# A change to a kernel

A Trainium2 kernel in raw Bass. Each change is traced through the code before it is run; then its result is given, and at the end why.

## The inputs

From the reference program:

~~~python
kernel_name = 'mk_adj_resnorm_d2_adj_r2_100cc3'
~~~

The reference program's inputs, by name, type and shape:

~~~text
x: float32 [8, 1024, 64]
adj: float32 [1024, 1024]
L0_gnn_weight: float32 [320, 64]
L0_gnn_bias: float32 [64]
L1_gnn_Wh: float32 [8, 64, 128]
L1_gnn_bh: float32 [8, 128]
L1_gnn_W_out: float32 [1024, 64]
L1_gnn_b_out: float32 [64]
~~~

## The kernel

This version passes the check below. Parts that the changes do not touch are left out, as marked.

~~~python
from contextlib import ExitStack
import concourse.bass as bass
from concourse import mybir
P = 128
ALU = mybir.AluOpType
ACT = mybir.ActivationFunctionType
F32 = mybir.dt.float32
F32R = mybir.dt.float32r
I32 = mybir.dt.int32
AX_X = mybir.AxisListType.X
NEG_INF = -1e16
NEVER = 1e30
LOWEST = -3e38
SLOPE = 0.01
EPS = 1e-5
BANK = 512
class Job:
    def __init__(self, pair, odd, shift=0):
        n = odd + shift
        self.pair = pair + n // 2
        self.odd = n % 2
        self.at = (pair, odd)
    def back(self, n):
        return Job(self.at[0], self.at[1], -n)
    def count(self, each, plus=0):
        return self.pair * (2 * each) + (self.odd * each + plus)
def wait(eng, sem, value):
    if isinstance(value, int) and value <= 0:
        return
    eng.wait_ge(sem, value)
def program(nc, x, adj, w0, b0, wh, bh, wout, bout, out):
    B, N, C = x.shape
    H, _, D = wh.shape
    NT = N // P
    HT = NT // 2
    JOBS1 = B * H
    JOBS = JOBS1 + B
    assert 2 * C == P and D == P and N == 2 * BANK and H % 2 == 0 and B % 2 == 0
    with ExitStack() as ctx:
        def sb(name, shape, dt=F32, to=ctx):
            return to.enter_context(nc.sbuf_tensor(name, shape, dt))
        def sem(name):
            return ctx.enter_context(nc.semaphore(name))
        x1_dram = nc.dram_tensor("x1_scratch", [B, P, NT * C], F32, kind="Internal").ap()
        graph = sb("graph", [P, NT, N])
        x_hi = sb("x_hi", [P, B, N], F32R)
        x_lo = sb("x_lo", [P, B, N], F32R)
        m_table = sb("m_table", [P, H // 2, 2, C], F32R)
        m_now = sb("m_now", [P, P], F32R)
        ident = sb("ident", [P, P])
        dup = sb("dup", [P, C])
        sel = sb("sel", [P, 2, P])
        head_bias = sb("head_bias", [P, H, 2])
        out_bias = sb("out_bias", [P, C])
        general = sb("general", [P, 1], I32)
        prologue(nc, ctx, sem, locals())
        attention(nc, ctx, sem, locals())
def prologue(nc, ctx, sem, env):
    x, adj, w0, b0, wh, bh, bout = (env[k] for k in ("x", "adj", "w0", "b0", "wh", "bh", "bout"))
    B, N, C, H, NT = (env[k] for k in ("B", "N", "C", "H", "NT"))
    graph, x_hi, x_lo, m_table, m_now, ident, dup, sel, head_bias, out_bias, general, x1_dram = (
        env[k] for k in ("graph", "x_hi", "x_lo", "m_table", "m_now", "ident", "dup", "sel", "head_bias",
                         "out_bias", "general", "x1_dram"))
    BC = B * C
    NP = B // 2
    assert B == NT and B == H
    with ExitStack() as tmp:
        def sb(name, shape, dt=F32):
            return tmp.enter_context(nc.sbuf_tensor(name, shape, dt))
        bank = tmp.enter_context(nc.psum_tensor("pro_psum", [P, 8, BANK], F32))
# ... lines 71 to 75 left out
        v_hi = sb("v_hi", [P, NT, BC], F32R)
        v_lo = sb("v_lo", [P, NT, BC], F32R)
# ... lines 78 to 80 left out
        rows = sb("rows", [P, 5, 2 * BC])
        resid, cen, sq = (rows[:, k].rearrange("p (k b c) -> p k b c", k=2, c=C) for k in range(3))
        x1 = rows[:, 3:5].rearrange("p k (b r c) -> p k b r c", r=2, c=C)
        stat = sb("stat", [P, 2, 4, B])
        half = sb("half", [P, B])
        diag = sb("diag", [P, NT])
        lows = sb("lows", [P, NT])
        xt = rows[:, 0:4].rearrange("p b n -> p (b n)").rearrange("p (b n) -> p b n", n=N)
        w_rows = x1[0:C, 1].rearrange("p b k c -> p b (k c)")
        w_t = x1[:, 0]
        diag_tiles = rows[:, 2].rearrange("p (t n) -> p t n", n=P)
        bad = sb("bad", [P, 4])
        bias_rows = sb("bias_rows", [H, P])
        badrow = sb("badrow", [1, 1])
        s_blank = sem("p_blank")
        s_adj = [sem(f"p_adj{t}") for t in range(NT)]
        s_x = [sem(f"p_x_pair{b}") for b in range(NP)]
        s_wk = sem("p_w0")
        s_w = sem("p_weights")
# ... lines 100 to 124 left out
        s_wtr = sem("p_w_turned")
        s_wtc = sem("p_w_turned_copied")
        s_m = sem("p_m")
        s_mhi = sem("p_m_high")
        s_mlo = sem("p_m_low")
        s_mfirst = sem("p_m_first")
        s_bad = sem("p_bad")
        s_badt = sem("p_bad_turned")
        s_setup = sem("p_setup_dve")
        block = tmp.enter_context(nc.Block())
        def adj_banks(t):
            return bank[:, 2 * (t % 2):2 * (t % 2) + 2, :].rearrange("p a (j n) -> p (a j) n", n=P)
        def x1_banks(t):
            return bank[:, 4 + 2 * (t % 2):6 + 2 * (t % 2), :].rearrange("p a (b n) -> p (a b) n", n=P)
        def u_banks(t):
            return bank[:, 4 * (t % 2):4 * (t % 2) + 4, 0:4 * C].rearrange("p b (k n) -> p b k n", k=2)
        m_bank = bank[:, 6, :].rearrange("p (h k c) -> p h k c", k=2, c=C)
        @block.sync
        def _(sp):
            for t in range(NT):
                sp.dma_start(graph[:, t, :], adj[t * P:(t + 1) * P, :]).then_inc(s_adj[t], 16)
            for t in range(NT):
                sp.wait_ge(s_x1, t + 1)
                sp.dma_start(x1_dram.rearrange("b p (t c) -> p t b c", c=C)[:, t], x1[:, t % 2, :, 0]
                             ).then_inc(s_st[t % 2], 16)
            sp.wait_ge(s_mlo, 1)
            sp.dma_start(m_now[:].bitcast(F32), m_table[:, 0].bitcast(F32).rearrange("p k c -> p (k c)")
                         ).then_inc(s_mfirst, 16)
            for k in range(2):
                sp.wait_ge(s_st[k], 16 * (NT // 2))
            sp.wait_ge(s_mfirst, 16)
        @block.scalar
        def _(act):
            for k in range(2):
                act.dma_start(wk[k * C:(k + 1) * C], w0.rearrange("(k c) o -> c k o", c=C)).then_inc(s_wk, 16)
            for b in range(B):
                act.dma_start(x0[:, :, b * C:(b + 1) * C],
                              x[b].rearrange("(t p) c -> p t c", p=P)).then_inc(s_x[b // 2], 16)
            act.dma_start(bias0[:], b0.rearrange("(a c) -> a c", a=1).broadcast_to([P, C])).then_inc(s_w, 16)
            act.dma_start(out_bias[:], bout.rearrange("(a c) -> a c", a=1).broadcast_to([P, C])).then_inc(s_w, 16)
            act.dma_start(w_rows, wh.rearrange("h c d -> c h d")).then_inc(s_w, 16)
            act.dma_start(bias_rows[:], bh).then_inc(s_w, 16)
            for b in range(NP):
                for t in range(2 * b, 2 * b + 2):
                    act.wait_ge(s_tr, t + 1)
                    nc.scalar.activation(adj_hi[:, :, t * P:(t + 1) * P], adj_banks(t), ACT.Copy).then_inc(s_ahi, 1)
                act.wait_ge(s_xtr, b + 1)
                nc.scalar.activation(xt[:, b], bank[:, 4 + 2 * (b % 2):6 + 2 * (b % 2), :].rearrange("p a n -> p (a n)"),
                                     ACT.Copy).then_inc(s_xtc, 1)
            for t in range(NT):
                act.wait_ge(s_u, t + 1)
                nc.scalar.activation(u_hi[:, t].rearrange("p (b n) -> p b n", b=NP), u_banks(t)[:, :, 1],
                                     ACT.Copy).then_inc(s_uc, 1)
            for t in range(NT):
                act.wait_ge(s_av, t + 1)
                nc.scalar.activation(v_hi[:, t], bank[:, t % 2, :], ACT.Copy).then_inc(s_vhi, 1)
            act.wait_ge(s_wtr, 1)
            for k in range(2):
                nc.scalar.activation(w_t[:, :, k, :], bank[:, 4, :].rearrange("p (h c) -> p h c", h=H),
                                     ACT.Copy).then_inc(s_wtc, 1)
            for k, factor in enumerate((1.0, -SLOPE)):
                nc.scalar.activation(head_bias[:, :, k], bank[:, 5, 0:H], ACT.Copy, scale=factor)
            act.wait_ge(s_m, 1)
            nc.scalar.activation(m_table[:], m_bank, ACT.Copy).then_inc(s_mhi, 1)
            def high_part(t):
                act.wait_ge(s_t1, t + 1)
                nc.scalar.activation(x_hi[:, :, t * P:(t + 1) * P], x1_banks(t), ACT.Copy).then_inc(s_hi, 1)
            for t in range(NT):
                if t >= 2:
                    high_part(t - 2)
                act.wait_ge(s_cen, t + 1)
                nc.scalar.activation(sq[:, t % 2], cen[:, t % 2], ACT.Square).then_inc(s_sq, 1)
            high_part(NT - 2)
            high_part(NT - 1)
        @block.gpsimd
        def _(pool):
            nc.gpsimd.memset(ident[:], 0.0)
            nc.gpsimd.memset(wbd[:], 0.0)
            nc.gpsimd.memset(sel[:], 0.0)
            nc.gpsimd.memset(half[:], -0.5).then_inc(s_blank, 1)
            pool.wait_ge(s_blank, 1)
            nc.gpsimd.affine_select(out=ident[:], in_=ident[:], compare_op=ALU.not_equal, fill=1.0, base=0,
                                    pattern=[[-1, P]], channel_multiplier=1).then_inc(s_id, 1)
            pool.wait_ge(s_w, 64)
            for t in range(NT):
                pool.wait_ge(s_ud, t + 1)
                nc.gpsimd.tensor_tensor(x0[:, t].rearrange("p (b c) -> p b c", b=B),
                                        x0[:, t].rearrange("p (b c) -> p b c", b=B),
                                        bias0[:].rearrange("p (a c) -> p a c", a=1).broadcast_to([P, B, C]),
                                        ALU.add).then_inc(s_own, 1)
            for t in range(NT):
                pool.wait_ge(s_sum, t + 1)
                nc.gpsimd.tensor_scalar(stat[:, t % 2, 1], stat[:, t % 2, 0], -1.0 / C, 0.0,
                                        ALU.mult, ALU.add).then_inc(s_lp, 1)
                pool.wait_ge(s_ssq, t + 1)
                nc.gpsimd.tensor_scalar(stat[:, t % 2, 3], stat[:, t % 2, 2], 1.0 / C, EPS,
                                        ALU.mult, ALU.add).then_inc(s_lp, 1)
                pool.wait_ge(s_lp, 3 * t + 2)
                nc.gpsimd.tensor_tensor(stat[:, t % 2, 3], stat[:, t % 2, 3], half[:], ALU.pow).then_inc(s_lp, 1)
        @block.vector
        def _(dve):
            dve.wait_ge(s_id, 1)
            nc.vector.tensor_tensor(dup[:], ident[:, 0:C], ident[:, C:P], ALU.add).then_inc(s_setup, 1)
            dve.wait_ge(s_setup, 1)
            for k in range(2):
                rows = slice(k * C, (k + 1) * C)
                nc.vector.tensor_copy(sel[rows, k, 0:C], dup[rows, :]).then_inc(s_setup, 1)
                nc.vector.tensor_copy(sel[rows, k, C:P], dup[rows, :]).then_inc(s_setup, 1)
            dve.wait_ge(s_wk, 32)
            dve.wait_ge(s_blank, 1)
            diagonal = [slice(k * C, (k + 1) * C) for k in range(2)]
            for k, part in enumerate(diagonal):
                nc.vector.tensor_tensor(wbd[part, 2, k, :], wk[part, 1, :], wk[part, 3, :], ALU.add).then_inc(s_wbd, 1)
                nc.vector.tensor_tensor(wbd[part, 1, k, :], wk[part, 2, :], wk[part, 4, :], ALU.add).then_inc(s_wbd, 1)
            dve.wait_ge(s_wbd, 4)
            for k, part in enumerate(diagonal):
                nc.vector.tensor_tensor(wbd[part, 0, k, :], wk[part, 0, :], wbd[part, 1, k, :],
                                        ALU.subtract).then_inc(s_wbd, 1)
            dve.wait_ge(s_wbd, 6)
            for k, part in enumerate(diagonal):
                nc.vector.tensor_tensor(wbd[part, 1, k, :], wbd[part, 1, k, :], wbd[part, 1, k, :],
                                        ALU.add).then_inc(s_wbd, 1)
            for t in range(NT):
                dve.wait_ge(s_ahi, t + 1)
                nc.vector.tensor_tensor(adj_lo[:, :, t * P:(t + 1) * P], adj_banks(t),
                                        adj_hi[:, :, t * P:(t + 1) * P].bitcast(F32), ALU.subtract).then_inc(s_alo, 1)
            for t in range(NT):
                dve.wait_ge(s_uc, t + 1)
                dst = x0[:, t].rearrange("p (b n) -> p b n", b=NP)
                nc.vector.tensor_tensor(dst, u_banks(t)[:, :, 0], dst, ALU.add)
                nc.vector.tensor_tensor(u_lo[:, t].rearrange("p (b n) -> p b n", b=NP), u_banks(t)[:, :, 1],
                                        u_hi[:, t].bitcast(F32).rearrange("p (b n) -> p b n", b=NP),
                                        ALU.subtract).then_inc(s_ud, 1)
            for t in range(NT):
                nc.vector.tensor_reduce(lows[:, t:t + 1], graph[:, t, :], AX_X, ALU.min).then_inc(s_bad, 1)
                dve.wait_ge(s_vhi, t + 1)
                nc.vector.tensor_tensor(v_lo[:, t], bank[:, t % 2, :], v_hi[:, t].bitcast(F32),
                                        ALU.subtract).then_inc(s_vlo, 1)
            for t in range(NT):
                nc.vector.tensor_tensor(diag_tiles[:, t, :], graph[:, t, t * P:(t + 1) * P], ident[:],
                                        ALU.mult).then_inc(s_bad, 1)
            dve.wait_ge(s_bad, 2 * NT)
            nc.vector.reduce_sum(diag[:], diag_tiles, AX_X).then_inc(s_bad, 1)
# ... lines 268 to 274 left out
            def residual(t):
                dve.wait_ge(s_av, NT + t + 1)
                if t == 0:
                    dve.wait_ge(s_own, NT)
                nc.vector.tensor_tensor(resid[:, t % 2].rearrange("p b c -> p (b c)"), bank[:, t % 2, :], x0[:, t],
                                        ALU.add).then_inc(s_r, 1)
                dve.wait_ge(s_r, t + 1)
                nc.vector.reduce_sum(stat[:, t % 2, 0], resid[:, t % 2], AX_X).then_inc(s_sum, 1)
            def low_part(t):
                dve.wait_ge(s_hi, t + 1)
                nc.vector.tensor_tensor(x_lo[:, :, t * P:(t + 1) * P], x1_banks(t),
                                        x_hi[:, :, t * P:(t + 1) * P].bitcast(F32), ALU.subtract).then_inc(s_lo, 1)
# ... lines 287 to 320 left out
        def _(pe):
# ... lines 322 to 371 left out
            def turn_x1(t):
                pe.wait_ge(s_x1, t + 1)
                if t >= 2:
                    pe.wait_ge(s_lo, t - 1)
                for b in range(B):
                    last = nc.tensor.transpose(x1_banks(t)[:, b, :], x1[:, t % 2, b].rearrange("p k c -> p (k c)"),
                                               ident[:])
                last.then_inc(s_t1, 1)
            for t in range(NT):
# ... lines 381 to 383 left out
                if t == 0:
# ... lines 385 to 389 left out
                    pe.wait_ge(s_bad, 2 * NT + 5)
                    nc.tensor.transpose(bank[0:1, 2, 0:P], bad[:, 3:4], ident[:]).then_inc(s_badt, 1)
                if t >= 2:
                    turn_x1(t - 2)
            turn_x1(NT - 2)
            turn_x1(NT - 1)
def attention(nc, ctx, sem, env):
    wh, wout, out = (env[k] for k in ("wh", "wout", "out"))
    B, N, C, H, D, NT, HT, JOBS1, JOBS = (env[k] for k in ("B", "N", "C", "H", "D", "NT", "HT", "JOBS1", "JOBS"))
    graph, x_hi, x_lo, m_table, m_now, ident, dup, sel, head_bias, out_bias, general, x1_dram = (
        env[k] for k in ("graph", "x_hi", "x_lo", "m_table", "m_now", "ident", "dup", "sel", "head_bias",
                         "out_bias", "general", "x1_dram"))
    def sb(name, shape, dt=F32):
        return ctx.enter_context(nc.sbuf_tensor(name, shape, dt))
    def ps(name, shape):
        return ctx.enter_context(nc.psum_tensor(name, shape, F32))
    scores = ps("scores", [P, 2, N])
    turned = ps("turned", [P, NT, P])
    mixed = ps("mixed", [P, BANK])
    small = ps("small", [P, BANK])
    gated = sb("gated", [P, 2, N])
    prob = sb("prob", [P, 4, N])
    prob_t = sb("prob_t", [P, 2, NT, BANK])
    y_parts = sb("y_parts", [P, 2, N], F32R)
    x_rows = sb("x_rows", [P, 2, NT * C])
    bias_now = sb("bias_now", [P, 2, 2])
    w_now = sb("w_now", [P, 2, D])
    wout_now = sb("wout_now", [P, 2, C])
    recip_b = sb("recip_b", [P, 2, BANK])
    mixed_n = sb("mixed_n", [P, BANK])
    head_neg = sb("head_neg", [P, 2, BANK])
    head_act = sb("head_act", [P, 2, BANK])
    h_acc = sb("h_acc", [P, B, BANK])
    y_raw = sb("y_raw", [P, N])
    row_max = sb("row_max", [P, NT])
    neg_max = sb("neg_max", [P, NT])
    mask_at = sb("mask_at", [P, NT])
# ... lines 427 to 436 left out
    s_shift = sem("shift_ready")
# ... lines 438 to 440 left out
    s_prob_t = sem("prob_t_ready")
    s_mixed = sem("mixed_ready")
    s_recip = sem("recip_ready")
    s_rst = sem("recip_stored")
    s_rbc = [sem(f"recip_spread{a}") for a in range(2)]
    s_norm = sem("mixed_n_ready")
    s_post = sem("post_product_ready")
    s_raw = sem("head_split_ready")
    s_act = sem("head_act_ready")
    s_out1 = sem("wout_product_ready")
    s_acc = sem("h_acc_ready")
    s_zero = sem("h_acc_zeroed")
    s_y = sem("y_product_ready")
# ... lines 454 to 459 left out
    s_hlo = sem("h_low_ready")
# ... lines 461 to 469 left out
    s_wl = [sem(f"w_loaded{k}") for k in range(2)]
# ... lines 471 to 474 left out
    def kind(n):
        return 0 if n < 0 or n >= JOBS else 1 if n < JOBS1 else 2
    def run(eng, body):
        def one(n):
            body(Job(n // 2, n % 2), kind(n + 1), kind(n), kind(n - 1), kind(n - 2))
# ... lines 480 to 491 left out
    def pair_ahead(job):
        return job.odd == 0 and not (isinstance(job.pair, int) and job.pair >= JOBS1 // 2 - 1)
    def own_rows(job):
        return slice(job.odd * C, (job.odd + 1) * C)
    def batch(job, k):
        return job.pair // (H // 2) if k == 1 else (job.pair - JOBS1 // 2) * 2 + job.odd
    def head(job):
        return (job.pair % (H // 2)) * 2 + job.odd
    recip_dram = nc.dram_tensor("recip_scratch", [2, N], F32, kind="Internal").ap()
    block = ctx.enter_context(nc.Block())
    @block.sync
    def _(sp):
        def load_m(pair):
            sp.wait_ge(s_y, pair * 2)
            sp.dma_start(m_now[:].bitcast(F32),
                         m_table[:, pair % (H // 2)].bitcast(F32).rearrange("p k c -> p (k c)")).then_inc(s_m, 16)
        def move_low(job):
            sp.wait_ge(s_ylow, job.count(2, 2))
            other = slice((1 - job.odd) * C, (2 - job.odd) * C)
            sp.dma_start(y_parts[other, job.odd].bitcast(F32), y_raw[own_rows(job), :]).then_inc(s_ylo[job.odd], 16)
        def load_rows(job):
            wait(sp, s_mixed, job.count(2, -2))
            sp.dma_start(x_rows[:, job.odd], x1_dram[batch(job, 1)]).then_inc(s_xr[job.odd], 16)
        def load_weights(job):
            wait(sp, s_out1, job.count(1, -1))
            sp.dma_start(bias_now[:, job.odd], head_bias[:, head(job)]).then_inc(s_wl[job.odd], 16)
            for k in range(2):
                sp.dma_start(w_now[k * C:(k + 1) * C, job.odd], wh[head(job)]).then_inc(s_wl[job.odd], 16)
            sp.dma_start(wout_now[:, job.odd], wout.rearrange("(h d) c -> h d c", h=H)[head(job)]
                         ).then_inc(s_wl[job.odd], 16)
        def spread_recip(job, a):
            row = recip_dram[job.odd, a * BANK:(a + 1) * BANK]
            sp.wait_ge(s_recip, job.count(2, a + 1))
            with nc.allow_non_contiguous_dma(reason="512 numbers"):
                sp.dma_start(row.rearrange("(t p) -> p t", p=P), recip[:, job.odd, a * HT:(a + 1) * HT]
                             ).then_inc(s_rst, 16)
            sp.wait_ge(s_rst, job.count(32, 16 * a + 16))
            sp.dma_start(recip_b[:, a], row.rearrange("(k n) -> k n", k=1).broadcast_to([P, BANK])
                         ).then_inc(s_rbc[a], 16)
        def body(job, nxt, now, bef, bef2):
            if now == 1 and pair_ahead(job):
                load_m(job.pair + 1)
            if now == 1:
                load_rows(job)
            if bef:
                spread_recip(job.back(1), 1)
            if nxt == 1:
                move_low(job.back(-1))
            if now == 1:
                load_weights(job)
            if now:
                spread_recip(job, 0)
            if bef2 == 2:
                j2 = job.back(2)
                b = batch(j2, 2)
                sp.wait_ge(s_fd, j2.count(5, 5 - 5 * JOBS1))
                sp.dma_start(out[b].rearrange("(t p) c -> p t c", p=P), y_out).then_inc(s_store, 16)
            if bef == 2:
                j1 = job.back(1)
                if isinstance(j1.pair, int) and j1.pair == JOBS1 // 2 and j1.odd == 0:
                    sp.wait_ge(s_out1, JOBS1)
                wait(sp, s_fd, j1.count(5, 0 - 5 * JOBS1))
                sp.dma_start(x1_b.rearrange("p t c -> p (t c)"), x1_dram[batch(j1, 2)]).then_inc(s_x1, 16)
        move_low(Job(0, 0))
        run(sp, body)
        sp.wait_ge(s_store, 16 * B)
    @block.tensor
    def _(pe):
        def y_product(pair, a):
            cols = slice(a * BANK, (a + 1) * BANK)
            b = pair // (H // 2)
            nc.tensor.matmul(small[:], m_now[:], x_hi[:, b, cols], start=True, stop=False)
            nc.tensor.matmul(small[:], m_now[:], x_lo[:, b, cols], start=False, stop=True).then_inc(s_y, 1)
        def h_product(job, a):
            b = batch(job, 2)
            pe.wait_ge(s_acc, b * H + H)
            nc.tensor.matmul(small[:], sel[:, a], h_acc[:, b], start=True, stop=True).then_inc(s_h, 1)
        def post_product(job, k, a):
            pe.wait_ge(s_norm, job.count(2, a + 1))
            if k == 1:
                pe.wait_ge(s_wl[job.odd], job.pair * 64 + 64)
                nc.tensor.matmul(small[:], w_now[:, job.odd], mixed_n[:], start=True,
                                 stop=True).then_inc(s_post, 1)
            else:
                for i in range(HT):
                    last = nc.tensor.matmul(small[:, i * C:(i + 1) * C], mixed_n[:, i * P:(i + 1) * P],
                                            dup[:], start=True, stop=True)
                last.then_inc(s_post, 1)
        def post_free(job, k, a):
            if k == 1:
                wait(pe, s_raw, job.count(2, a + 1))
            elif k == 2:
                pe.wait_ge(s_fin, job.count(2, a + 1 - 2 * JOBS1))
        def body(job, nxt, now, bef, bef2):
            j1, j2, jn = job.back(1), job.back(2), job.back(-1)
            def mix(t):
                a, pair = t // HT, t % HT
                if pair == 0:
                    pe.wait_ge(s_prob_t, j1.count(NT, a * HT + HT))
                    wait(pe, s_norm, j1.count(2, a))
                if t == 0:
                    if bef == 1:
# ... lines 594 to 675 left out
    def _(act):
        def y_copy(pair, a):
            act.wait_ge(s_y, pair * 2 + (a + 1))
            nc.scalar.activation(y_raw[:, a * BANK:(a + 1) * BANK], small[:], ACT.Copy).then_inc(s_yraw, 1)
        def y_high(job):
            rows = own_rows(job)
            act.wait_ge(s_yraw, job.pair * 2 + 2)
            nc.scalar.activation(y_parts[rows, job.odd], y_raw[rows, :], ACT.Copy).then_inc(s_yhi, 1)
        def h_high(job, a):
            cols = slice(a * BANK, (a + 1) * BANK)
            act.wait_ge(s_h, job.count(2, a + 1 - 2 * JOBS1))
            wait(act, s_hrow, job.count(1, -JOBS1))
            rows = slice(a * C, (a + 1) * C)
            nc.scalar.activation(h_now[rows, :], small[rows, :], ACT.Copy)
            nc.scalar.activation(y_parts[:, job.odd, cols], small[:], ACT.Copy)
            if isinstance(job.pair, int) and job.pair == JOBS1 // 2 and job.odd == 0:
                act.wait_ge(s_ylo[1], JOBS1 // 2 * 16)
            wait(act, s_hlo, job.count(2, a - 1 - 2 * JOBS1))
            nc.scalar.activation(y_raw[:, cols], small[:], ACT.Copy).then_inc(s_hhi, 1)
        def head_out(job, a):
            act.wait_ge(s_post, job.count(2, a + 1))
            wait(act, s_out1, job.count(1, 0))
            nc.scalar.activation(head_act[:, a], small[:], ACT.Relu, bias=bias_now[:, job.odd, 0:1], scale=1.0)
            nc.scalar.activation(head_neg[:, a], small[:], ACT.Relu, bias=bias_now[:, job.odd, 1:2],
                                 scale=-SLOPE).then_inc(s_raw, 1)
        def body(job, nxt, now, bef, bef2):
            j1, j2, jn = job.back(1), job.back(2), job.back(-1)
            for t in range(NT):
                if (t >= 1 and now) or (t < 1 and bef):
                    act.wait_ge(s_shift, job.count(NT, t))
                    wait(act, s_turned, job.count(NT, t - 4))
                    k = (t - 1) % NT
                    nc.scalar.activation(prob[:, k % 4], gated[:, k % 2], ACT.Exp, bias=neg_max[:, k:k + 1],
                                         scale=1.0).then_inc(s_exp, 1)
                if (t >= 3 and now) or (t < 3 and bef):
                    k = (t - 3) % NT
                    act.wait_ge(s_turned, job.count(NT, t - 2))
                    if k % HT == 0:
                        wait(act, s_mixed, (job if t >= 3 else j1).count(2, k // HT - 1))
                    nc.scalar.activation(prob_t[:, k // HT, :, (k % HT) * P:(k % HT + 1) * P], turned[:],
                                         ACT.Copy).then_inc(s_prob_t, 1)
                if t == 1 and bef2 == 1:
                    head_out(j2, 1)
                if t == 3 and now == 2:
                    act.wait_ge(s_hrow, job.count(1, 1 - JOBS1))
                    act.wait_ge(s_mixed, job.count(2, -2))
                    nc.scalar.activation(x_rows[:, job.odd].rearrange("p (a i c) -> p i a c", a=2, c=C),
                                         small[:].rearrange("p (i a c) -> p i a c", a=2, c=C),
                                         ACT.Copy).then_inc(s_hrc, 1)
                if t == 1 and nxt == 1:
                    y_high(jn)
                if t in (5, 6) and now == 1 and pair_ahead(job):
                    if t == 5:
                        act.wait_ge(s_ylo[1], job.pair * 16 + 16)
                    y_copy(job.pair + 1, t - 5)
                if t in (4, 5) and nxt == 2:
                    h_high(jn, t - 4)
                if t == 7 and bef == 1:
                    head_out(j1, 0)
# ... lines 735 to 739 left out
    def _(pool):
        nc.gpsimd.memset(h_acc[:], 0.0).then_inc(s_zero, 1)
        for k, value in enumerate((-1.0, -0.5, -1.0 / C, 1.0 / C, EPS)):
            nc.gpsimd.memset(consts[:, k], value).then_inc(s_consts, 1)
        pool.wait_ge(s_consts, 5)
        def y_low(job, a, shifts):
            rows, cols = own_rows(job), slice(a * BANK, (a + 1) * BANK)
            pool.wait_ge(s_yhi, job.count(1, 1))
            wait(pool, s_shift, shifts)
            nc.gpsimd.tensor_tensor(y_raw[rows, cols], y_raw[rows, cols], y_parts[rows, job.odd, cols].bitcast(F32),
                                    ALU.subtract).then_inc(s_ylow, 1)
            pool.wait_ge(s_ylow, job.count(2, a + 1))
        def h_low(job, a, shifts):
            cols = slice(a * BANK, (a + 1) * BANK)
            pool.wait_ge(s_hsp, job.count(4, 2 * a + 2 - 4 * JOBS1))
            pool.wait_ge(s_shift, shifts)
            nc.gpsimd.tensor_tensor(y_parts[C:P, job.odd, cols], y_raw[C:P, cols],
                                    y_parts[C:P, job.odd, cols].bitcast(F32), ALU.subtract).then_inc(s_hlo, 1)
            pool.wait_ge(s_hlo, job.count(2, a + 1 - 2 * JOBS1))
        def leaky(job, a):
            pool.wait_ge(s_raw, job.count(2, a + 1))
            nc.gpsimd.tensor_tensor(head_act[:, a], head_act[:, a], head_neg[:, a], ALU.subtract).then_inc(s_act, 1)
        def body(job, nxt, now, bef, bef2):
            j1, j2, jn = job.back(1), job.back(2), job.back(-1)
            for t in range(NT):
                if now:
                    pool.wait_ge(s_gated, job.count(NT, t + 1))
                    nc.gpsimd.tensor_tensor(neg_max[:, t:t + 1], row_max[:, t:t + 1], consts[:, 0, 0:1], ALU.mult)
                    nc.gpsimd.tensor_scalar(mask_at[:, t:t + 1], row_max[:, t:t + 1], 0.0, NEVER, ALU.is_le,
                                            ALU.mult).then_inc(s_shift, 1)
                if t in (2, 3) and nxt == 1:
                    y_low(jn, t - 2, job.count(NT, t + 1))
                if t == 2 and bef2 == 1:
                    leaky(j2, 1)
                if t in (4, 5) and nxt == 2:
                    h_low(jn, t - 4, job.count(NT, t + 1))
                if t == 7 and bef == 1:
                    leaky(j1, 0)
                if bef2 == 2 and t == 3:
                    pool.wait_ge(s_fs, j2.count(2, 1 - 2 * JOBS1))
                    nc.gpsimd.tensor_tensor(stat[:, 1], stat[:, 0], consts[:, 2], ALU.mult).then_inc(s_fp, 1)
                if bef2 == 2 and t == 4:
                    pool.wait_ge(s_fs, j2.count(2, 2 - 2 * JOBS1))
                    nc.gpsimd.tensor_tensor(stat[:, 3], stat[:, 2], consts[:, 3], ALU.mult).then_inc(s_fp, 1)
                    pool.wait_ge(s_fp, j2.count(4, 2 - 4 * JOBS1))
                    nc.gpsimd.tensor_tensor(stat[:, 3], stat[:, 3], consts[:, 4], ALU.add).then_inc(s_fp, 1)
                    pool.wait_ge(s_fp, j2.count(4, 3 - 4 * JOBS1))
                    nc.gpsimd.tensor_tensor(stat[:, 3], stat[:, 3], consts[:, 1], ALU.pow).then_inc(s_fp, 1)
        for a in range(2):
            y_low(Job(0, 0), a, 0)
        run(pool, body)
    @block.vector
    def _(dve):
        def h_parts(job, a):
            cols = slice(a * BANK, (a + 1) * BANK)
            dve.wait_ge(s_hhi, job.count(2, a + 1 - 2 * JOBS1))
            nc.vector.tensor_scalar(x_hi[:, batch(job, 2), cols], y_parts[:, job.odd, cols].bitcast(F32), 1.0, None,
                                    ALU.mult).then_inc(s_hsp, 1)
            nc.vector.tensor_tensor(x_lo[:, batch(job, 2), cols], y_raw[:, cols],
                                    y_parts[:, job.odd, cols].bitcast(F32), ALU.subtract).then_inc(s_hsp, 1)
        def reciprocals(job, a):
            dve.wait_ge(s_prob, job.count(NT, a * HT + HT))
            cols = slice(a * HT, (a + 1) * HT)
            nc.vector.reciprocal(recip[:, job.odd, cols], row_sum[:, job.odd, cols]).then_inc(s_recip, 1)
        def normalise(job, a):
            dve.wait_ge(s_mixed, job.count(2, a + 1))
            dve.wait_ge(s_rbc[a], job.count(16, 16))
            wait(dve, s_post, job.count(2, a))
            nc.vector.tensor_tensor(mixed_n[:], mixed[:], recip_b[:, a], ALU.mult).then_inc(s_norm, 1)
        def accumulate(job):
            dve.wait_ge(s_out1, job.count(1, 1))
            wait(dve, s_acc, job.count(1, 0))
            b = batch(job, 1)
            nc.vector.tensor_tensor(h_acc[:, b], small[:], h_acc[:, b], ALU.add).then_inc(s_acc, 1)
        def final_rows(job, a):
            dve.wait_ge(s_post, job.count(2, a + 1))
            if isinstance(job.pair, int):
                wait(dve, s_fd, job.count(5, 1 - 5 * JOBS1 - 5))
            else:
                dve.wait_ge(s_gated, job.count(NT, 2 * NT))
            nc.vector.tensor_tensor(fin[:, a * HT:(a + 1) * HT, :],
                                    small[:, 0:HT * C].rearrange("p (t c) -> p t c", c=C),
                                    out_bias[:].rearrange("p (a c) -> p a c", a=1).broadcast_to([P, HT, C]),
                                    ALU.add).then_inc(s_fin, 1)
        def spread(row):
            return row.rearrange("p (t c) -> p t c", c=1).broadcast_to([P, NT, C])
        def final_steps(job, part):
# ... lines 827 to 837 left out
            elif part == 1:
                dve.wait_ge(s_fp, n * 4 + 1)
                dve.wait_ge(s_fs, n * 2 + 1)
                nc.vector.tensor_tensor(fin2, fin2, spread(stat[:, 1]), ALU.add).then_inc(s_fd, 1)
                dve.wait_ge(s_fd, n * 5 + 3)
                wait(dve, s_store, n * 16)
                nc.vector.tensor_tensor(y_out, fin2, fin2, ALU.mult).then_inc(s_fd, 1)
                dve.wait_ge(s_fd, n * 5 + 4)
                nc.vector.reduce_sum(stat[:, 2], y_out, AX_X).then_inc(s_fs, 1)
            else:
                dve.wait_ge(s_fp, n * 4 + 4)
                dve.wait_ge(s_fs, n * 2 + 2)
                nc.vector.tensor_tensor(y_out, fin2, spread(stat[:, 3]), ALU.mult).then_inc(s_fd, 1)
        def pipeline(general_graph):
            def body(job, nxt, now, bef, bef2):
                j1, j2, jn = job.back(1), job.back(2), job.back(-1)
                for t in range(NT):
                    if t == 2 and bef:
                        reciprocals(j1, 1)
                    if t == 6 and now:
                        reciprocals(job, 0)
                    if (t >= 2 and now) or (t < 2 and bef):
                        k = (t - 2) % NT
                        dve.wait_ge(s_exp, job.count(NT, t - 1))
                        nc.vector.scalar_tensor_tensor(
                            out=prob[:, k % 4], in0=gated[:, k % 2], scalar=mask_at[:, k:k + 1], in1=prob[:, k % 4],
                            op0=ALU.not_equal, op1=ALU.mult,
                            accum_out=row_sum[:, (job if t >= 2 else j1).odd, k:k + 1]).then_inc(s_prob, 1)
                    if t == 0 and bef2:
                        normalise(j2, 1)
                    if t == 0 and bef2 == 2:
                        final_rows(j2, 0)
                    if t == 2 and bef2 == 2:
                        final_rows(j2, 1)
                    if t == 3 and bef2 == 2:
                        final_steps(j2, 0)
                    if t == (4 if nxt == 2 else 5) and bef2 == 1:
                        accumulate(j2)
                    if t == 4 and bef:
                        normalise(j1, 0)
                    if t == 4 and bef2 == 2:
                        final_steps(j2, 1)
                    if t in (5, 6) and nxt == 2:
                        h_parts(jn, t - 5)
                    if t == 6 and bef2 == 2:
                        final_steps(j2, 2)
                    if now:
                        n = job.count(2 * NT, 2 * t)
                        dve.wait_ge(s_scores, job.count(NT, t + 1))
                        wait(dve, s_prob, job.count(NT, t - 1))
                        nc.vector.memset(idle[:, t:t + 1], 0.0)
                        ins = nc.vector.tensor_tensor_reduce(
                            out=gated[:, t % 2], in0=scores[:, t % 2], in1=graph[:, t], scale=1.0, scalar=LOWEST,
                            op0=ALU.mult, op1=ALU.max, accum_out=row_max[:, t:t + 1])
                        if not general_graph:
                            ins.then_inc(s_gated, 1)
                        else:
                            ins.then_inc(s_gen, 1)
                            dve.wait_ge(s_gen, n + 1)
                            zeros = prob[:, t % 4]
                            nc.vector.tensor_scalar(zeros, gated[:, t % 2], 0.0, NEG_INF, ALU.is_equal,
                                                    ALU.mult).then_inc(s_gen, 1)
                            dve.wait_ge(s_gen, n + 2)
                            nc.vector.memset(idle[:, t:t + 1], 0.0)
                            nc.vector.tensor_tensor_reduce(
                                out=gated[:, t % 2], in0=gated[:, t % 2], in1=zeros, scale=1.0, scalar=LOWEST,
                                op0=ALU.add, op1=ALU.max, accum_out=row_max[:, t:t + 1]).then_inc(s_gated, 1)
# ... lines 905 to 911 left out
_INS = ['x', 'adj', 'L0_gnn_weight', 'L0_gnn_bias', 'L1_gnn_Wh', 'L1_gnn_bh', 'L1_gnn_W_out', 'L1_gnn_b_out']
def kernel(**inputs):
# ... lines 914 to 919 left out
    for name in _INS:
        a = _np.ascontiguousarray(inputs[name])
        arrays[f"in_{name}"] = a
        args.append(nc.dram_tensor(f"in_{name}", a.shape, _mybir.dt.from_np(a.dtype), kind="ExternalInput").ap())
    args.append(nc.dram_tensor("out_0", inputs['x'].shape, _mybir.dt.float32, kind="ExternalOutput").ap())
# ... lines 925 to 928 left out
~~~

## The check

Each version is built for the chip and then run in the instruction-level simulator with its race detector on. The run must end, and the outputs must be finite and agree with the reference within bounds. A version can fail by a data race, a semaphore race, a deadlock, NaN or inf, wrong values, a read of memory that it has not written, or a refusal by the build. The simulator fills memory that was never written with NaN and refuses most reads of bytes that still belong to an earlier tile. The race detector takes semaphore waits and drains, with what follows from them, as order. Queue order serves between TensorE's matmuls and transposes, except in the row-tile case below; on another engine it does not order a compute instruction's write after an earlier compute instruction's read, whatever the distance. It also counts as data races, when nothing orders them, two engines on one PSUM bank and 32-partition quadrant, reads included; two matmuls from different row tiles of one tiling mode into one bank and quadrant; and two Pool instructions in which different Q7 cores both read or both write the same 16 partitions, the cores being counted from each operand's start partition. A wait on an engine's compute instruction covers its earlier compute instructions. Most reads of SBUF or PSUM bytes last written under another tensor's name are refused, padding included.

## Change 1, to the kernel above

~~~diff
--- before.py
+++ after.py
@@ -41,6 +41,7 @@
             return to.enter_context(nc.sbuf_tensor(name, shape, dt))
         def sem(name):
             return ctx.enter_context(nc.semaphore(name))
+        w_dram = nc.dram_tensor("w_scratch", [H, C, 2, D], F32, kind="Internal").ap()
         x1_dram = nc.dram_tensor("x1_scratch", [B, P, NT * C], F32, kind="Internal").ap()
         graph = sb("graph", [P, NT, N])
         x_hi = sb("x_hi", [P, B, N], F32R)
@@ -58,9 +59,9 @@
 def prologue(nc, ctx, sem, env):
     x, adj, w0, b0, wh, bh, bout = (env[k] for k in ("x", "adj", "w0", "b0", "wh", "bh", "bout"))
     B, N, C, H, NT = (env[k] for k in ("B", "N", "C", "H", "NT"))
-    graph, x_hi, x_lo, m_table, m_now, ident, dup, sel, head_bias, out_bias, general, x1_dram = (
+    graph, x_hi, x_lo, m_table, m_now, ident, dup, sel, head_bias, out_bias, general, x1_dram, w_dram = (
         env[k] for k in ("graph", "x_hi", "x_lo", "m_table", "m_now", "ident", "dup", "sel", "head_bias",
-                         "out_bias", "general", "x1_dram"))
+                         "out_bias", "general", "x1_dram", "w_dram"))
     BC = B * C
     NP = B // 2
     assert B == NT and B == H
@@ -87,6 +88,8 @@
         lows = sb("lows", [P, NT])
         xt = rows[:, 0:4].rearrange("p b n -> p (b n)").rearrange("p (b n) -> p b n", n=N)
         w_rows = x1[0:C, 1].rearrange("p b k c -> p b (k c)")
+        w_hi, w_lo = (part[0:C, NT - 2:].rearrange("p t c -> p (t c)").rearrange("p (h d) -> p h d", h=H)
+                      for part in (v_hi, v_lo))
         w_t = x1[:, 0]
         diag_tiles = rows[:, 2].rearrange("p (t n) -> p t n", n=P)
         bad = sb("bad", [P, 4])
@@ -128,9 +131,11 @@
         s_mhi = sem("p_m_high")
         s_mlo = sem("p_m_low")
         s_mfirst = sem("p_m_first")
+        s_whi = sem("p_w_high")
+        s_wlo = sem("p_w_low")
+        s_wst = sem("p_w_parts_stored")
         s_bad = sem("p_bad")
         s_badt = sem("p_bad_turned")
-        s_setup = sem("p_setup_dve")
         block = tmp.enter_context(nc.Block())
         def adj_banks(t):
             return bank[:, 2 * (t % 2):2 * (t % 2) + 2, :].rearrange("p a (j n) -> p (a j) n", n=P)
@@ -143,6 +148,10 @@
         def _(sp):
             for t in range(NT):
                 sp.dma_start(graph[:, t, :], adj[t * P:(t + 1) * P, :]).then_inc(s_adj[t], 16)
+            sp.wait_ge(s_wlo, 1)
+            for k, part in enumerate((w_hi, w_lo)):
+                sp.dma_start(w_dram[:, :, k, :].rearrange("h c d -> c h d"), part.bitcast(F32)).then_inc(s_wst, 16)
+            sp.wait_ge(s_wst, 32)
             for t in range(NT):
                 sp.wait_ge(s_x1, t + 1)
                 sp.dma_start(x1_dram.rearrange("b p (t c) -> p t b c", c=C)[:, t], x1[:, t % 2, :, 0]
@@ -175,8 +184,12 @@
                 act.wait_ge(s_u, t + 1)
                 nc.scalar.activation(u_hi[:, t].rearrange("p (b n) -> p b n", b=NP), u_banks(t)[:, :, 1],
                                      ACT.Copy).then_inc(s_uc, 1)
+            act.wait_ge(s_w, 64)
+            nc.scalar.activation(w_hi, w_rows, ACT.Copy).then_inc(s_whi, 1)
             for t in range(NT):
                 act.wait_ge(s_av, t + 1)
+                if t == NT - 2:
+                    act.wait_ge(s_wst, 32)
                 nc.scalar.activation(v_hi[:, t], bank[:, t % 2, :], ACT.Copy).then_inc(s_vhi, 1)
             act.wait_ge(s_wtr, 1)
             for k in range(2):
@@ -224,12 +237,12 @@
         @block.vector
         def _(dve):
             dve.wait_ge(s_id, 1)
-            nc.vector.tensor_tensor(dup[:], ident[:, 0:C], ident[:, C:P], ALU.add).then_inc(s_setup, 1)
-            dve.wait_ge(s_setup, 1)
+            nc.vector.tensor_tensor(dup[:], ident[:, 0:C], ident[:, C:P], ALU.add)
+            dve.wait_ge(s_blank, 1)
             for k in range(2):
-                rows = slice(k * C, (k + 1) * C)
-                nc.vector.tensor_copy(sel[rows, k, 0:C], dup[rows, :]).then_inc(s_setup, 1)
-                nc.vector.tensor_copy(sel[rows, k, C:P], dup[rows, :]).then_inc(s_setup, 1)
+                part = slice(k * C, (k + 1) * C)
+                for i in range(2):
+                    nc.vector.tensor_tensor(sel[part, k, i * C:(i + 1) * C], ident[part, 0:C], ident[part, C:P], ALU.add)
             dve.wait_ge(s_wk, 32)
             dve.wait_ge(s_blank, 1)
             diagonal = [slice(k * C, (k + 1) * C) for k in range(2)]
@@ -255,6 +268,8 @@
                 nc.vector.tensor_tensor(u_lo[:, t].rearrange("p (b n) -> p b n", b=NP), u_banks(t)[:, :, 1],
                                         u_hi[:, t].bitcast(F32).rearrange("p (b n) -> p b n", b=NP),
                                         ALU.subtract).then_inc(s_ud, 1)
+            dve.wait_ge(s_whi, 1)
+            nc.vector.tensor_tensor(w_lo, w_rows, w_hi.bitcast(F32), ALU.subtract).then_inc(s_wlo, 1)
             for t in range(NT):
                 nc.vector.tensor_reduce(lows[:, t:t + 1], graph[:, t, :], AX_X, ALU.min).then_inc(s_bad, 1)
                 dve.wait_ge(s_vhi, t + 1)
@@ -394,11 +409,11 @@
             turn_x1(NT - 2)
             turn_x1(NT - 1)
 def attention(nc, ctx, sem, env):
-    wh, wout, out = (env[k] for k in ("wh", "wout", "out"))
+    wout, out = (env[k] for k in ("wout", "out"))
     B, N, C, H, D, NT, HT, JOBS1, JOBS = (env[k] for k in ("B", "N", "C", "H", "D", "NT", "HT", "JOBS1", "JOBS"))
-    graph, x_hi, x_lo, m_table, m_now, ident, dup, sel, head_bias, out_bias, general, x1_dram = (
+    graph, x_hi, x_lo, m_table, m_now, ident, dup, sel, head_bias, out_bias, general, x1_dram, w_dram = (
         env[k] for k in ("graph", "x_hi", "x_lo", "m_table", "m_now", "ident", "dup", "sel", "head_bias",
-                         "out_bias", "general", "x1_dram"))
+                         "out_bias", "general", "x1_dram", "w_dram"))
     def sb(name, shape, dt=F32):
         return ctx.enter_context(nc.sbuf_tensor(name, shape, dt))
     def ps(name, shape):
@@ -413,10 +428,12 @@
     y_parts = sb("y_parts", [P, 2, N], F32R)
     x_rows = sb("x_rows", [P, 2, NT * C])
     bias_now = sb("bias_now", [P, 2, 2])
-    w_now = sb("w_now", [P, 2, D])
+    w_now = sb("w_now", [P, 2, 2, D], F32R)
     wout_now = sb("wout_now", [P, 2, C])
-    recip_b = sb("recip_b", [P, 2, BANK])
+    recip_b = sb("recip_b", [P, BANK])
     mixed_n = sb("mixed_n", [P, BANK])
+    mixed_hi = sb("mixed_hi", [P, BANK], F32R)
+    mixed_lo = sb("mixed_lo", [P, BANK], F32R)
     head_neg = sb("head_neg", [P, 2, BANK])
     head_act = sb("head_act", [P, 2, BANK])
     h_acc = sb("h_acc", [P, B, BANK])
@@ -444,6 +461,8 @@
     s_rst = sem("recip_stored")
     s_rbc = [sem(f"recip_spread{a}") for a in range(2)]
     s_norm = sem("mixed_n_ready")
+    s_nhi = sem("mixed_high_ready")
+    s_nlo = sem("mixed_low_ready")
     s_post = sem("post_product_ready")
     s_raw = sem("head_split_ready")
     s_act = sem("head_act_ready")
@@ -516,7 +535,8 @@
             wait(sp, s_out1, job.count(1, -1))
             sp.dma_start(bias_now[:, job.odd], head_bias[:, head(job)]).then_inc(s_wl[job.odd], 16)
             for k in range(2):
-                sp.dma_start(w_now[k * C:(k + 1) * C, job.odd], wh[head(job)]).then_inc(s_wl[job.odd], 16)
+                sp.dma_start(w_now[k * C:(k + 1) * C, job.odd].bitcast(F32), w_dram[head(job)]
+                             ).then_inc(s_wl[job.odd], 16)
             sp.dma_start(wout_now[:, job.odd], wout.rearrange("(h d) c -> h d c", h=H)[head(job)]
                          ).then_inc(s_wl[job.odd], 16)
         def spread_recip(job, a):
@@ -526,7 +546,7 @@
                 sp.dma_start(row.rearrange("(t p) -> p t", p=P), recip[:, job.odd, a * HT:(a + 1) * HT]
                              ).then_inc(s_rst, 16)
             sp.wait_ge(s_rst, job.count(32, 16 * a + 16))
-            sp.dma_start(recip_b[:, a], row.rearrange("(k n) -> k n", k=1).broadcast_to([P, BANK])
+            sp.dma_start(recip_b[:], row.rearrange("(k n) -> k n", k=1).broadcast_to([P, BANK])
                          ).then_inc(s_rbc[a], 16)
         def body(job, nxt, now, bef, bef2):
             if now == 1 and pair_ahead(job):
@@ -534,13 +554,13 @@
             if now == 1:
                 load_rows(job)
             if bef:
-                spread_recip(job.back(1), 1)
+                spread_recip(job.back(1), 0)
             if nxt == 1:
                 move_low(job.back(-1))
             if now == 1:
                 load_weights(job)
-            if now:
-                spread_recip(job, 0)
+            if bef:
+                spread_recip(job.back(1), 1)
             if bef2 == 2:
                 j2 = job.back(2)
                 b = batch(j2, 2)
@@ -567,12 +587,15 @@
             pe.wait_ge(s_acc, b * H + H)
             nc.tensor.matmul(small[:], sel[:, a], h_acc[:, b], start=True, stop=True).then_inc(s_h, 1)
         def post_product(job, k, a):
-            pe.wait_ge(s_norm, job.count(2, a + 1))
             if k == 1:
+                pe.wait_ge(s_nlo, job.count(2, a + 1))
                 pe.wait_ge(s_wl[job.odd], job.pair * 64 + 64)
-                nc.tensor.matmul(small[:], w_now[:, job.odd], mixed_n[:], start=True,
+                nc.tensor.matmul(small[:], w_now[:, job.odd, 0], mixed_hi[:], start=True, stop=False)
+                nc.tensor.matmul(small[:], w_now[:, job.odd, 0], mixed_lo[:], start=False, stop=False)
+                nc.tensor.matmul(small[:], w_now[:, job.odd, 1], mixed_hi[:], start=False,
                                  stop=True).then_inc(s_post, 1)
             else:
+                pe.wait_ge(s_norm, job.count(2, a + 1))
                 for i in range(HT):
                     last = nc.tensor.matmul(small[:, i * C:(i + 1) * C], mixed_n[:, i * P:(i + 1) * P],
                                             dup[:], start=True, stop=True)
@@ -692,6 +715,10 @@
                 act.wait_ge(s_ylo[1], JOBS1 // 2 * 16)
             wait(act, s_hlo, job.count(2, a - 1 - 2 * JOBS1))
             nc.scalar.activation(y_raw[:, cols], small[:], ACT.Copy).then_inc(s_hhi, 1)
+        def mixed_high(job, a):
+            act.wait_ge(s_norm, job.count(2, a + 1))
+            wait(act, s_post, job.count(2, a))
+            nc.scalar.activation(mixed_hi[:], mixed_n[:], ACT.Copy).then_inc(s_nhi, 1)
         def head_out(job, a):
             act.wait_ge(s_post, job.count(2, a + 1))
             wait(act, s_out1, job.count(1, 0))
@@ -722,6 +749,10 @@
                     nc.scalar.activation(x_rows[:, job.odd].rearrange("p (a i c) -> p i a c", a=2, c=C),
                                          small[:].rearrange("p (i a c) -> p i a c", a=2, c=C),
                                          ACT.Copy).then_inc(s_hrc, 1)
+                if t == 0 and bef2 == 1:
+                    mixed_high(j2, 1)
+                if t == 4 and bef == 1:
+                    mixed_high(j1, 0)
                 if t == 1 and nxt == 1:
                     y_high(jn)
                 if t in (5, 6) and now == 1 and pair_ahead(job):
@@ -756,6 +787,9 @@
             nc.gpsimd.tensor_tensor(y_parts[C:P, job.odd, cols], y_raw[C:P, cols],
                                     y_parts[C:P, job.odd, cols].bitcast(F32), ALU.subtract).then_inc(s_hlo, 1)
             pool.wait_ge(s_hlo, job.count(2, a + 1 - 2 * JOBS1))
+        def mixed_low(job, a):
+            pool.wait_ge(s_nhi, job.count(2, a + 1))
+            nc.gpsimd.tensor_tensor(mixed_lo[:], mixed_n[:], mixed_hi[:].bitcast(F32), ALU.subtract).then_inc(s_nlo, 1)
         def leaky(job, a):
             pool.wait_ge(s_raw, job.count(2, a + 1))
             nc.gpsimd.tensor_tensor(head_act[:, a], head_act[:, a], head_neg[:, a], ALU.subtract).then_inc(s_act, 1)
@@ -767,12 +801,16 @@
                     nc.gpsimd.tensor_tensor(neg_max[:, t:t + 1], row_max[:, t:t + 1], consts[:, 0, 0:1], ALU.mult)
                     nc.gpsimd.tensor_scalar(mask_at[:, t:t + 1], row_max[:, t:t + 1], 0.0, NEVER, ALU.is_le,
                                             ALU.mult).then_inc(s_shift, 1)
+                if t == 0 and bef2 == 1:
+                    mixed_low(j2, 1)
                 if t in (2, 3) and nxt == 1:
                     y_low(jn, t - 2, job.count(NT, t + 1))
                 if t == 2 and bef2 == 1:
                     leaky(j2, 1)
                 if t in (4, 5) and nxt == 2:
                     h_low(jn, t - 4, job.count(NT, t + 1))
+                if t == 4 and bef == 1:
+                    mixed_low(j1, 0)
                 if t == 7 and bef == 1:
                     leaky(j1, 0)
                 if bef2 == 2 and t == 3:
@@ -805,7 +843,7 @@
             dve.wait_ge(s_mixed, job.count(2, a + 1))
             dve.wait_ge(s_rbc[a], job.count(16, 16))
             wait(dve, s_post, job.count(2, a))
-            nc.vector.tensor_tensor(mixed_n[:], mixed[:], recip_b[:, a], ALU.mult).then_inc(s_norm, 1)
+            nc.vector.tensor_tensor(mixed_n[:], mixed[:], recip_b[:], ALU.mult).then_inc(s_norm, 1)
         def accumulate(job):
             dve.wait_ge(s_out1, job.count(1, 1))
             wait(dve, s_acc, job.count(1, 0))
@@ -852,10 +890,10 @@
             def body(job, nxt, now, bef, bef2):
                 j1, j2, jn = job.back(1), job.back(2), job.back(-1)
                 for t in range(NT):
-                    if t == 2 and bef:
+                    if t == 1 and bef:
+                        reciprocals(j1, 0)
+                    if t == 5 and bef:
                         reciprocals(j1, 1)
-                    if t == 6 and now:
-                        reciprocals(job, 0)
                     if (t >= 2 and now) or (t < 2 and bef):
                         k = (t - 2) % NT
                         dve.wait_ge(s_exp, job.count(NT, t - 1))
~~~

### Trace

1. Hunks in order.
 - `w_dram` [8, 64, 2, 128] is added and passed to both phases.
 - `w_hi`/`w_lo` are views of the last two slots of `v_hi`/`v_lo`. `s_whi`, `s_wlo`, `s_wst` come in and `s_setup` goes.
 - SP stores both parts. ACT makes `w_hi`, and waits for `s_wst` at t = 6. DVE makes `w_lo`.
 - `sel` is built from `ident`, not `dup`.
 - `w_now` becomes [P,2,2,128] F32R, `recip_b` shrinks to [P,512], and `mixed_hi`/`mixed_lo` are added with `s_nhi`/`s_nlo`.
 - `load_weights` reads `w_dram`. `spread_recip` and `reciprocals` move to `j1`.
 - `post_product` uses three F32R matmuls.
 - `mixed_high` (ACT) and `mixed_low` (Pool) run at t = 0 and t = 4.

2. Sizes: B = H = NT = 8, C = 64, BC = 512. `v_hi[0:C, 6:]` is [64,2,512], flattened to 1024 and split as [8,128]. `w_rows` is [64,8,128], so shapes agree and both start at partition 0. `w_rows` lies in row 4 of `rows`, while `xt` covers rows 0 to 3, so `xt` does not overwrite it. ACT waits `s_w` 64 (four DMAs of 16) before `w_hi`. DVE reads `w_rows` after `s_whi`, an ACT instruction behind that wait.

3. Can the v loop overwrite `w_hi` before the stores have read it? Slots 0 to 5 do not overlap. At t = 6 ACT does `act.wait_ge(s_wst, 32)`, the full count of both DMAs. DVE writes `v_lo[:, 6]` only after `s_vhi` 7, which follows that wait. Both slots are protected. SP reaches the stores after only issuing the adjacency loads, and `s_wlo` needs nothing from SP, so no cycle. SP waits `s_wst` 32 before any attention load, so `w_dram` is written before it is read.

4. `sel` was memset on Pool before `half`, whose `s_blank` DVE now awaits, and `ident` is covered by `s_id`. Each write covers one 64-partition half with both inputs on the same start partition. The value equals `dup`. DVE no longer reads `dup` here; later DVE increments such as `s_wbd` cover its write. The printed waits on `s_setup` all leave with it.

5. `load_weights`: `w_now[k*C.., odd]` is [64,2,128], as is `w_dram[head]`. The increments are still 16 + 32 + 16 = 64, matching `job.pair * 64 + 64`. Overwriting parity `odd` waits `s_out1` n−1, so job n−2's output product is done, and its posts precede that on PE. The count is sound.

6. `recip_b` now has one slot. Does the DMA for a = 1 land while `normalise(j1, 0)` reads? SP waits `s_recip` 2(n−1)+2, given by `reciprocals(j1, 1)` at DVE t = 5, after `normalise(j1, 0)` at t = 4. A wait on an engine's compute instruction covers its earlier compute instructions, so the read is over. For a = 0: `reciprocals(j1, 0)` at t = 1 follows `normalise(j2, 1)` at t = 0. For n = 1 there is no earlier reader. For the last body, n = JOBS+1, bef is 2 and `spread_recip` still runs; the following drain body is whatever `run` emits, not shown. The two broadcasts are ordered with each other through the same chain, and `s_rst` is awaited at 32j+16 and 32j+32.

7. Does the later reciprocal starve anything? `normalise(j1, 0)` needs `spread_recip(j1, 0)`, which on SP sits behind `load_m` and `load_rows` (`s_mixed` 2n−2, from job n−2). Neither needs DVE t = 4 of this body. `spread_recip(j1, 1)` sits behind `move_low(jn)` (Pool t = 3) and `load_weights` (`s_out1` of j2, also needed by `accumulate` at t = 5). Its consumer is `normalise` at t = 0 of the next body. At the layer switch the store waits for DVE t = 6, then `x1_b` is loaded, and the next spread is needed only at t = 4 of the next body. No cycle appears in printed lines.

8. `mixed_hi`: ACT waits `s_norm` 2j+a+1 and `s_post` 2j+a. The previous post followed `s_nlo`, so PE and Pool have finished with both parts. `mixed_lo` is written after `s_nhi`, which inherits that. `normalise` waits `s_post`, hence after ACT and Pool read `mixed_n`. Only kind 1 jobs raise `s_nhi`/`s_nlo`, jobs 0 to JOBS1−1 without gaps, so counts hold; kind 2 keeps `s_norm`.

9. ACT t = 4 waits for DVE t = 4, whose `prob` step needs only the exp of ACT t = 3; `s_mixed` for (j1, 0) is already demanded by ACT t = 3. Pool t = 0 first waits `s_gated` 8n+1, so PE must issue the first scores of job n before blocking on `s_nlo` for (j2, 1). The position of that `post_product` lies in PE's left-out body and cannot be checked.

10. Pool cores: `y_low` can start at partition 64. At t = 2 it waits `s_shift` 8n+3, whose instructions follow `mixed_low(j2, 1)` of t = 0. `h_low` at t = 4 stands before `mixed_low(j1, 0)` and ends by waiting on its own `s_hlo`; at t = 5 it waits a shift that follows `mixed_low`. Both orders are covered.

11. Operands: all three matmuls take F32R on both sides, K = 128, M = 128, N = 512, one bank, start only on the first. Omitting lo×lo loses only a second-order term. Pool touches SBUF only.

12. Space, per partition in bytes. Persistent: 98304 + 2048 + 512 + 512 + 256 + 1024 + 64 + 256 + 4 = 102980. Printed attention tensors: 8192 + 16384 + 32768 + 8192 + 4096 + 16 + 2048 + 512 + 2048 + 2048 + 4096 + 4096 + 4096 + 16384 + 4096 + 96 = 109168. Sum 212148, against about 208 KiB by the Trainium skill's SBUF page. That leaves about 700 bytes for left-out tensors: `row_sum`, `recip`, `idle`, `consts`, `stat` come to about 448. `fin`, `x1_b`, `y_out`, `h_now` would have to be views; the `s_out1` JOBS1 wait before `x1_b` is loaded points to a shared buffer. The net growth is 3072, and the total cannot be completed.

13. Weighing: no printed fault stands. The remaining risks are the unseen declarations (space) and the unseen place of the PE post product (deadlock). The riskiest new access is the single `recip_b`, closed by `reciprocals(j1, 1)` at t = 5 following `normalise(j1, 0)` at t = 4. The forecast is a pass.

Verdict before the run: it passes the check (chance of passing: 80 in 100).

### Result

The version passed the check.

## Why change 1 passed

A near version failed with a data race:

~~~text
RaceCondition: Serialization hazard (Pool instruction with Q7 core 4 reading SBUF partitions 64-79 then Pool instruction with Q7 core 0 reading SBUF partitions 64-79): the earlier instruction is Pool instruction #1443 and engine Pool is only synchronized with Pool instructions through #1442 when the current instruction issues; two Q7 cores both reading, or both writing, the same 16 SBUF partitions at the same time can corrupt data and hang the Pool engine (seen on trn2 hardware). Make the Pool engine wait for the earlier instruction's completion before it issues the current one.
Earlier instruction:
[cut]
~~~

From that version to this one:

~~~diff
--- before.py
+++ after.py
@@ -804,6 +804,4 @@
                 if t == 0 and bef2 == 1:
                     mixed_low(j2, 1)
-                if t == 4 and bef == 1:
-                    mixed_low(j1, 0)
                 if t in (2, 3) and nxt == 1:
                     y_low(jn, t - 2, job.count(NT, t + 1))
@@ -812,4 +810,6 @@
                 if t in (4, 5) and nxt == 2:
                     h_low(jn, t - 4, job.count(NT, t + 1))
+                if t == 4 and bef == 1:
+                    mixed_low(j1, 0)
                 if t == 7 and bef == 1:
                     leaky(j1, 0)
~~~

The easiest place to break is Pool at t = 4 of the bodies where `nxt == 2` and `bef == 1`. There `h_low` reads operands that start at partition C = 64, so its core 0 reads partitions 64-79. `mixed_low` starts at partition 0, so its core 4 reads those same partitions.

The deciding rule comes from the message: Pool must wait for the earlier instruction's completion before it issues the second.

In the near version `mixed_low(j1, 0)` stood before `h_low(jn, t - 4, ...)`. The wait `pool.wait_ge(s_shift, shifts)` asks for 8n+5, raised by the `mask_at` instruction issued before `mixed_low`. That order likely gives the message's "only synchronized with Pool instructions through #1442", with #1443 being `mixed_low`; the operand lines are cut.

This version runs `h_low` first, and it ends with `pool.wait_ge(s_hlo, job.count(2, a + 1 - 2 * JOBS1))`, so its reads are over before `mixed_low`. The second `h_low`, at t = 5, waits for `s_shift` 8n+6. The instruction that raises it follows `mixed_low`, and a wait on an engine's compute instruction covers its earlier compute instructions. The other call, `mixed_low(j2, 1)` at t = 0, is covered before `y_low` by `s_shift` 8n+3.

On a chip. No chip run of this version is shown, and a pass in the simulator leaves that open.

The trace in hindsight. The forecast was right. Step 10 decided it: it set `y_low`, which can start at partition 64, and `h_low` against `mixed_low`, and named both the `s_hlo` wait and the t = 5 shift.

Step 6 is false in "For the last body, n = JOBS+1, bef is 2": `bef` is kind(n−1) = kind(72) = 0 there, since JOBS = 72. It is 2 at n = 72, and at n = 73 only `bef2` is 2.

Step 3 overstates in "`s_wlo` needs nothing from SP": on DVE it stands behind the `s_ahi` waits, which follow ACT's `s_tr` waits and so the turned adjacency tiles that SP loads. SP has issued those loads before it waits for `s_wlo`, so its conclusion of no cycle stands.

The byte sum of step 12 recounts to 212148. Its total, and the place of PE's post product in step 9, rested on left-out lines. The pass settles both doubts for the build and the simulator.

To carry over. When a full-partition Pool instruction is added next to one whose operands start at partition 64, check in both orders that Pool drains in between or waits on an increment raised by the earlier instruction or a later compute instruction of Pool, not only on one issued before it.
